# A change to a kernel

A Trainium2 kernel in Tile for eight cores. Each change is traced through the code before it is run; then its result is given, and at the end why.

## The inputs

From the reference program:

~~~python
kernel_name = 'mk_xattn_seq_d2_seqx_r2_630cf9'
~~~

The reference program's inputs, by name, type and shape, before any split over the cores:

~~~text
x: bfloat16 [32, 224, 512]
ctx_512: bfloat16 [32, 750, 256]
L0_xattn_Wq: bfloat16 [512, 512]
L0_xattn_bq: bfloat16 [512]
L0_xattn_Wk: bfloat16 [256, 512]
L0_xattn_bk: bfloat16 [512]
L0_xattn_Wv: bfloat16 [256, 512]
L0_xattn_bv: bfloat16 [512]
L0_xattn_gamma: bfloat16 [512]
L0_xattn_beta: bfloat16 [512]
L1_xattn_Wq: bfloat16 [512, 512]
L1_xattn_bq: bfloat16 [512]
L1_xattn_Wk: bfloat16 [256, 512]
L1_xattn_bk: bfloat16 [512]
L1_xattn_Wv: bfloat16 [256, 512]
L1_xattn_bv: bfloat16 [512]
L1_xattn_gamma: bfloat16 [512]
L1_xattn_beta: bfloat16 [512]
~~~

## The kernel

This version passes the check below.

~~~python
import math
import concourse.bass as bass
from concourse import mybir
from concourse.libnrt import (
    PhysicalAddress,
    get_dma_mask_from_physical,
    logical_to_physical_core_id,
)
from concourse.masks import make_identity
AF = mybir.ActivationFunctionType
ALU = mybir.AluOpType
BF = mybir.dt.bfloat16
F32 = mybir.dt.float32
PSUM = bass.MemoryType.PSUM
NB = 4
T = 224
TH = 112
M = 750
MP = 125
NJ = 6
E = 512
L = 256
SCALE = 1.0 / math.sqrt(E)
EPS = 1e-6
def input_shard_spec():
    b = (("core_a", "core_b", "hbm"), None, None)
    return {"x": b, "ctx_512": b}
def kernel(tc, ins, outs):
    nc = tc.nc
    out = outs[0]
    nc.scalar.preload_act_table_set("natural_log_exp_and_others")
    with (
        tc.tile_pool(name="const", bufs=1) as cp,
        tc.tile_pool(name="work", bufs=2) as wp,
        tc.tile_pool(name="ps", bufs=1, space=PSUM) as pp,
    ):
        wq, wk, wv, bkc, gb, bb = {}, {}, {}, {}, {}, {}
        W = {(l, n): ins[f"L{l}_xattn_{n}"][:] for l in (0, 1) for n in ("Wq", "Wk", "Wv", "bk", "bv", "gamma", "beta")}
        for l in (0, 1):
            wq[l] = cp.tile([128, 4, E], BF, name=f"wq{l}")
            wk[l] = cp.tile([128, 2, E], BF, name=f"wk{l}")
            wv[l] = cp.tile([128, 2, E], BF, name=f"wv{l}")
            bkc[l] = cp.tile([128, 4], BF, name=f"bkc{l}")
            gb[l] = cp.tile([TH, E], BF, name=f"gb{l}")
            bb[l] = cp.tile([TH, E], BF, name=f"bb{l}")
        gcol = cp.tile([128, 4], BF, name="gcol")
        xn = cp.tile([113, 2 * NB, E], BF, name="xn")
        yn = cp.tile([113, 2 * NB, E], BF, name="yn")
        cn = cp.tile([MP, NB, NJ, L], BF, name="cn")
        def load_w(l):
            nc.sync.dma_start(out=wk[l][:], in_=W[l, "Wk"].rearrange("(k p) e -> p k e", p=128))
            wqr = W[l, "Wq"].rearrange("(k p) e -> p k e", p=128)
            for k in range(0, 4, 2):
                nc.sync.dma_start(out=wq[l][:, k:k + 2, :], in_=wqr[:, k:k + 2, :])
            nc.sync.dma_start(out=bkc[l][:], in_=W[l, "bk"].rearrange("(k p) -> p k", p=128))
        def load_b(b):
            nc.sync.dma_start(out=xn[0:TH, 2 * b:2 * b + 2, :], in_=ins["x"][b].rearrange("(h p) e -> p h e", p=TH))
            nc.sync.dma_start(out=cn[:, b], in_=ins["ctx_512"][b].rearrange("(j p) l -> p j l", p=MP))
        with tc.manual_schedule(engines={mybir.EngineType.PE, mybir.EngineType.Activation, mybir.EngineType.DVE, mybir.EngineType.Pool}):
            wz = cp.tile([128, 512], BF, name="wz")
            nc.vector.memset(wz[:], 0.0)
            wps = pp.tile([128, 512], F32, name="tr", bufs=1)
            for _ in range(7):
                nc.tensor.matmul(wps[:], wz[:, 0:128], wz[:], start=True, stop=True)
            load_w(0)
            load_b(0)
            load_b(1)
            nc.sync.dma_start(out=wv[0][:], in_=W[0, "Wv"].rearrange("(k p) e -> p k e", p=128))
            nc.gpsimd.dma_start(out=xn[TH:113, :, :], in_=W[0, "bv"].unsqueeze(0).unsqueeze(0).to_broadcast([1, 2 * NB, E]))
            nc.gpsimd.dma_start(out=yn[TH:113, :, :], in_=W[1, "bv"].unsqueeze(0).unsqueeze(0).to_broadcast([1, 2 * NB, E]))
            nc.gpsimd.dma_start(out=gcol[:], in_=W[0, "gamma"].rearrange("(k p) -> p k", p=128))
            load_b(2)
            load_w(1)
            load_b(3)
            for l in (0, 1):
                if l == 1:
                    nc.sync.dma_start(out=wv[1][:], in_=W[1, "Wv"].rearrange("(k p) e -> p k e", p=128))
                nc.sync.dma_start(out=gb[l][:], in_=W[l, "gamma"].unsqueeze(0).to_broadcast([TH, E]))
                nc.sync.dma_start(out=bb[l][:], in_=W[l, "beta"].unsqueeze(0).to_broadcast([TH, E]))
            idn = cp.tile([128, 128], BF, name="idn")
            make_identity(nc, idn[:])
            ipat = cp.tile([113, 2, TH], BF, name="ipat")
            for h in range(2):
                nc.vector.tensor_copy(ipat[:, h, :], idn[0:113, 0:TH])
            ipat_fix = ipat
            epsc = cp.tile([128, 1], F32, name="epsc")
            nc.vector.memset(epsc[:], EPS)
            rz = [cp.tile([MP, NJ, 113], BF, name=f"rz{i}") for i in range(2)]
            for t in rz:
                nc.vector.memset(t[:], 0.0)
            ctxT = cp.tile([128, NB, 2, NJ, 128], BF, name="ctxT")
            xT = [cp.tile([128, 4, NB * T], BF, name=f"xT{l}") for l in (0, 1)]
            def tpose(dst, src, on_act):
                if on_act:
                    nc.scalar.activation(dst, src, AF.Copy)
                else:
                    nc.vector.tensor_copy(dst, src)
            A = [cp.tile([128, 4, L + 2], BF, name=f"A{l}") for l in (0, 1)]
            wT = {}
            gcolf = cp.tile([128, 4], F32, name="gcolf")
            banks = {"lg": 2, "qk": 1, "sp": 1, "pc": 1, "pr": 2, "tr": 1}
            def w_tk(l):
                wqT = wp.tile([128, 4, 4, 128], BF, name="wqT")
                wkT = wp.tile([128, 4, L + 1], BF, name="wkT")
                wT[l] = (wqT, wkT)
                tk = pp.tile([128, 4, L], BF, name="tr", bufs=1)
                for ft in range(4):
                    for lt in range(2):
                        nc.tensor.transpose(tk[:, ft, lt * 128:lt * 128 + 128], wk[l][:, lt, ft * 128:ft * 128 + 128], idn[:])
                def ev():
                    if l:
                        nc.vector.tensor_copy(wkT[:, :, 0:L], tk[:])
                    else:
                        nc.vector.tensor_copy(wkT[:, 0:2, 0:L], tk[:, 0:2, :])
                        nc.scalar.activation(wkT[:, 2:4, 0:L], tk[:, 2:4, :], AF.Copy)
                    if l:
                        evb()
                        nc.vector.tensor_copy(gcolf[:], gcol[:])
                def evb():
                    nc.vector.tensor_copy(wkT[:, :, L], bkc[l][:])
                return ev if l else (ev, evb)
            def w_tq(l, q, bank, on_act=False):
                wqT = wT[l][0]
                tq = pp.tile([128, 2, 4, 128], BF, name=bank, bufs=banks[bank])
                for i in range(2):
                    for ft in range(4):
                        et = 2 * q + i
                        nc.tensor.transpose(tq[:, i, ft, :], wq[l][:, et, ft * 128:ft * 128 + 128], idn[:])
                def ev():
                    if l:
                        tpose(wqT[:, 2 * q:2 * q + 2], tq[:], on_act)
                    else:
                        nc.vector.tensor_copy(wqT[:, 2 * q], tq[:, 0])
                        nc.scalar.activation(wqT[:, 2 * q + 1], tq[:, 1], AF.Copy)
                return ev
            def w_a(l, et, bank):
                wqT, wkT = wT[l]
                ap = pp.tile([128, 512], F32, name=bank, bufs=banks[bank])
                for ft in range(4):
                    nc.tensor.matmul(ap[:, 0:L + 1], wqT[:, et, ft, :], wkT[:, ft, :], start=(ft == 0), stop=(ft == 3))
                def ev():
                    if l == 0 and et % 2:
                        nc.vector.tensor_copy(A[l][:, et, 0:L + 1], ap[:, 0:L + 1])
                    elif l == 0:
                        nc.scalar.activation(A[l][:, et, 0:L + 1], ap[:, 0:L + 1], AF.Copy)
                    else:
                        nc.scalar.activation(A[l][:, et, 0:L + 1], ap[:, 0:L + 1], AF.Copy, scale=gcolf[:, et:et + 1])
                return ev
            def prep_x(b):
                t = pp.tile([128, 4, 2, TH], BF, name="tr", bufs=1)
                for h in range(2):
                    for et in range(4):
                        nc.tensor.transpose(t[:, et, h, :], xn[0:TH, 2 * b + h, et * 128:et * 128 + 128], idn[0:TH, 0:TH])
                return lambda: nc.vector.tensor_copy(xT[0][:, :, b * T:b * T + T], t[:].rearrange("p e h t -> p e (h t)"))
            def prep_c(b, lt, on_act, bank="tr"):
                t = pp.tile([128, 8, 128], BF, name=bank, bufs=banks[bank])
                for j in range(NJ):
                    nc.tensor.transpose(t[:, j, 0:MP], cn[:, b, j, lt * 128:lt * 128 + 128], idn[0:MP, 0:MP])
                return lambda: tpose(ctxT[:, b, lt, :, 0:MP], t[:, 0:NJ, 0:MP], on_act)
            class Step:
                def __init__(self, l, b):
                    self.l, self.b = l, b
                def q(self):
                    l, b = self.l, self.b
                    qk = pp.tile([128, 2, T], F32, name="qk", bufs=1)
                    for lt in range(2):
                        for et in range(4):
                            nc.tensor.matmul(qk[:, lt, :], A[l][:, et, lt * 128:lt * 128 + 128],
                                             xT[l][:, et, b * T:b * T + T], start=(et == 0), stop=(et == 3))
                    sp = pp.tile([128, 512], F32, name="sp", bufs=1)
                    for et in range(4):
                        nc.tensor.matmul(sp[:, 0:T], A[l][:, et, L:L + 1].to_broadcast([128, 128]), xT[l][:, et, b * T:b * T + T],
                                         start=(et == 0), stop=(et == 3))
                    self.qk_t, self.s_t = qk, sp
                def qev(self):
                    qk, sp = self.qk_t, self.s_t
                    self.qkT = wp.tile([128, 2, T], BF, name="qkT")
                    nc.scalar.activation(self.qkT[:], qk[:], AF.Copy)
                    self.sb = wp.tile([128, T], F32, name="sb")
                    nc.scalar.activation(self.sb[:], sp[:, 0:T], AF.Copy)
                    self.lo = wp.tile([MP, NJ, T], F32, name="lo")
                    self.nm = wp.tile([MP, NJ], F32, name="nm")
                    self.zs = wp.tile([MP, NJ], F32, name="zs")
                    self.P = wp.tile([MP, NJ, T], BF, name="P")
                    self.lg = {}
                def logits(self, jp):
                    lg = self.lg[jp] = pp.tile([MP, 2, 256], F32, name="lg", bufs=2)
                    for i in range(2):
                        j = 2 * jp + i
                        for lt in range(2):
                            nc.tensor.matmul(lg[:, i, 0:T], ctxT[:, self.b, lt, j, 0:MP], self.qkT[:, lt, :],
                                             start=(lt == 0), stop=(lt == 1))
                def ttr(self, j):
                    nc.vector.tensor_tensor_reduce(self.lo[:, j, :], self.lg[j // 2][:, j % 2, 0:T], self.sb[0:MP, :],
                                                   -SCALE, 3.0e38, op0=ALU.add, op1=ALU.min,
                                                   accum_out=self.nm[:, j:j + 1])
                def ex(self, j):
                    nc.scalar.activation(self.P[:, j, :], self.lo[:, j, :], AF.Exp, bias=self.nm[:, j:j + 1], scale=-1.0,
                                         accum_out=self.zs[:, j:j + 1])
                def rc(self, j0, j1):
                    if j0 == 0:
                        self.r = wp.tile([MP, NJ], F32, name="r")
                        self.rz = rz[self.b % 2]
                        self.cs_t = wp.tile([MP, NJ, L], BF, name="cs")
                    nc.vector.reciprocal(self.r[:, j0:j1], self.zs[:, j0:j1])
                def rzc(self):
                    nc.vector.tensor_copy(self.rz[:, :, TH], self.r[:])
                def cs(self, j, eng=nc.vector):
                    eng.tensor_scalar(self.cs_t[:, j, :], cn[:, self.b, j, :], self.r[:, j:j + 1], None, op0=ALU.mult)
                def p1(self, t0=0, t1=T, ident=False):
                    self.p1_t = pp.tile([128, 512], F32, name="sp" if t0 == 0 else "tr", bufs=1)
                    if t0 == 0:
                        self.lm = wp.tile([113, 2, TH], BF, name="lm")
                    for j in range(NJ):
                        nc.tensor.matmul(self.p1_t[0:113, t0:t1], self.rz[:, j, :], self.P[:, j, t0:t1],
                                         start=(j == 0), stop=(j == NJ - 1 and not ident))
                    if ident:
                        nc.tensor.matmul(self.p1_t[0:113, t0:t1], idn[0:TH, 0:113], idn[0:TH, 0:TH],
                                         start=False, stop=True)
                def lmev(self, t0=0, t1=T, on_act=False):
                    o, i = self.lm[:].rearrange("p h t -> p (h t)"), ipat[:].rearrange("p h t -> p (h t)")
                    if on_act:
                        nc.scalar.activation(o[:, t0:t1], self.p1_t[0:113, t0:t1], AF.Copy)
                    else:
                        nc.vector.tensor_tensor(o[:, t0:t1], self.p1_t[0:113, t0:t1], i[:, t0:t1], op=ALU.add)
                def pc(self, lt, js, t0=0, t1=T):
                    if not hasattr(self, "pc_t"):
                        self.pc_t = pp.tile([128, 2, T], F32, name="pc" if t0 == 0 else "qk", bufs=1)
                    if not hasattr(self, "pcT"):
                        self.pcT = wp.tile([128, 2, T], BF, name="pcT")
                    for j in js:
                        nc.tensor.matmul(self.pc_t[:, lt, t0:t1], self.cs_t[:, j, lt * 128:lt * 128 + 128],
                                         self.P[:, j, t0:t1], start=(j == 2 and (lt == 0 or t1 - t0 < T)),
                                         stop=(j == 5 and (lt == 1 or t1 - t0 < T)))
                def pcev(self, t0=0, t1=T):
                    nc.scalar.activation(self.pcT[:, :, t0:t1], self.pc_t[:, :, t0:t1], AF.Copy)
                def pr(self, h):
                    l, b = self.l, self.b
                    res = xn if l == 0 else yn
                    if h == 0:
                        self.st = wp.tile([TH, 2, 6], F32, name="st")
                        self.mv = wp.tile([TH, 2, 2], F32, name="mv")
                        self.rs_t = wp.tile([TH, 2], F32, name="rs")
                        self.nmr = wp.tile([TH, 2], F32, name="nmr")
                        self.n = wp.tile([TH, 2, E], BF, name="n")
                        self.prs = {}
                    pr = self.prs[h] = pp.tile([TH, E], F32, name="pr", bufs=2)
                    nc.tensor.matmul(pr[:], self.lm[:, h, :], res[:, 2 * b + h, :], start=True, stop=False)
                    for lt in range(2):
                        nc.tensor.matmul(pr[:], self.pcT[:, lt, h * TH:h * TH + TH], wv[l][:, lt, :],
                                         start=False, stop=(lt == 1))
                def bn(self, h):
                    nc.vector.bn_stats(self.st[:, h, :], self.prs[h][:])
                    nc.vector.bn_aggr(self.mv[:, h, :], self.st[:, h, :])
                def rs(self, h0=0, h1=2):
                    rs, mv = self.rs_t[:, h0:h1], self.mv[:, h0:h1]
                    nc.scalar.activation(rs, mv[:, :, 1], AF.Ln, bias=epsc[0:TH, :])
                    nc.scalar.activation(rs, rs, AF.Exp, scale=-0.5)
                def nmrc(self, h0=0, h1=2):
                    nc.vector.scalar_tensor_tensor(self.nmr[:, h0:h1], self.mv[:, h0:h1, 0], -1.0,
                                                   self.rs_t[:, h0:h1], op0=ALU.mult, op1=ALU.mult)
                def final1(self, h):
                    self.t = wp.tile([TH, E], BF, name="g")
                    for e in (slice(0, E // 2), slice(E // 2, E)):
                        nc.vector.scalar_tensor_tensor(self.t[:, e], self.prs[h][:, e], self.mv[:, h, 0:1],
                                                       gb[1][:, e], op0=ALU.subtract, op1=ALU.mult)
                def final2(self, h, e0, e1):
                    nc.vector.scalar_tensor_tensor(fin[self.b, h][:, e0:e1], self.t[:, e0:e1], self.rs_t[:, h:h + 1],
                                                   bb[1][:, e0:e1], op0=ALU.mult, op1=ALU.add)
                def norm(self, h):
                    nc.scalar.activation(self.n[:, h, :], self.prs[h][:], AF.Identity, bias=self.nmr[:, h:h + 1],
                                         scale=self.rs_t[:, h:h + 1])
                def ntr(self):
                    t = pp.tile([128, 4, 2, TH], BF, name="tr", bufs=1)
                    for h in range(2):
                        for et in range(4):
                            nc.tensor.transpose(t[:, et, h, :], self.n[:, h, et * 128:et * 128 + 128], idn[0:TH, 0:TH])
                    return lambda: nc.vector.tensor_copy(xT[1][:, :, self.b * T:self.b * T + T],
                                                         t[:].rearrange("p e h t -> p e (h t)"))
                def affine(self, h, eng):
                    g = wp.tile([TH, E], BF, name="g")
                    eng.tensor_tensor(g[:], self.n[:, h, :], gb[self.l][:], op=ALU.mult)
                    dst = yn[0:TH, 2 * self.b + h, :] if self.l == 0 else fin[self.b, h][:]
                    eng.tensor_tensor(dst, g[:], bb[self.l][:], op=ALU.add)
            pieces = {b: [(0, 0, E), (1, 0, E)] for b in range(NB)}
            pieces[NB - 1] = [(0, 0, E), (1, 0, E // 2), (1, E // 2, E)]
            recv = {(b, p): cp.tile([TH, 8, p[2] - p[1]], BF, name=f"recv{b}_{p[0]}_{p[1]}")
                    for b in range(NB) for p in pieces[b]}
            keys = list(recv)
            fin = {(b, h): cp.tile([TH, E], BF, name=f"fin{b}_{h}") for b in range(NB) for h in range(2)}
            def send(cc, b, pc):
                key = (b, pc)
                h, e0, e1 = pc
                src_t = fin[b, h][:, e0:e1]
                rv, sem = recv[key], cc.sems[keys.index(key)]
                for arm in tc.SwitchCoreId([mybir.EngineType.Pool, mybir.EngineType.SP], n=128):
                    me = arm.logical % 8
                    base = arm.logical - me
                    root = logical_to_physical_core_id(base, arm.node_id_4)
                    if me:
                        pa = PhysicalAddress.from_phys(root, node_id=arm.node_id_4)
                        cc.remote_dma(rv[:, me], src_t, remote_sem=sem, pid=pa.pnc,
                                      routing_id=pa.rid,
                                      dma_engine_mask=get_dma_mask_from_physical(arm.pa.phys, root))
                    else:
                        if key == keys[0]:
                            cc.wait_entry_barrier(synchronizes=[t[:] for t in recv.values()])
                        n_inc = 0
                        for k in range(1, 8):
                            src = logical_to_physical_core_id(base + k, arm.node_id_4)
                            n_inc += bin(get_dma_mask_from_physical(src, root)).count("1")
                        ov = out[:].rearrange("(r b) (h p) e -> p r b h e", b=NB, p=TH)
                        nc.sync.dma_start(out=ov[:, 0, b, h, e0:e1], in_=src_t)
                        cc.wait_inc(sem, n_inc, acquire=[rv[:]])
                        nc.sync.dma_start(out=ov[:, 1:8, b, h, e0:e1], in_=rv[:, 1:8])
            S = [Step(0, b) for b in range(NB)] + [Step(1, b) for b in range(NB)]
            ev_k = w_tk(0)
            ev_k[0]()
            ev0 = w_tq(0, 0, "pr")
            ev0()
            ev1 = w_tq(0, 1, "pr")
            ev1()
            ev_k[1]()
            ev = [w_a(0, 0, "qk"), w_a(0, 1, "pc")]
            ex0 = prep_x(0)
            for e in ev:
                e()
            ev = [w_a(0, 2, "lg"), w_a(0, 3, "lg")]
            ex0()
            for e in ev:
                e()
            ev = [prep_c(0, 0, False, "pr"), prep_c(0, 1, True, "pr")]
            S[0].q()
            for e in ev:
                e()
            S[0].qev()
            fill = {
                0: "x1 c10 c11 x2 c20 c21",
                1: "x3 tk tq0 tq1",
                2: "c30 c31 n0 a0,a1",
                3: "a2,a3 - n1",
                4: "- - n2",
                5: "- - n3",
            }
            def filler(w, k):
                bank = "pr" if k == 0 else "tr"
                if w[0] == "x":
                    return prep_x(int(w[1]))
                if w[0] == "c":
                    return prep_c(int(w[1]), int(w[2]), w == "c20", bank)
                if w[0] == "n":
                    return S[int(w[1])].ntr()
                if w == "tk":
                    return w_tk(1)
                if w[:2] == "tq":
                    return w_tq(1, int(w[2]), "tr")
                return w_a(1, int(w[1]), ("tr", "qk")[int(w[1]) % 2])
            with tc.collective(replica_groups=[list(range(8))], shared_outs=[t[:] for t in recv.values()],
                               sems=len(keys)) as cc:
                pend = []
                late = lambda: None
                for k in range(8):
                    nx = S[k]
                    pv = S[k - 1] if k >= 1 else None
                    qq = S[k + 1] if k + 1 < 8 else None
                    fl = fill.get(k, "").split()
                    def fpe():
                        w = fl.pop(0) if fl else "-"
                        if w != "-":
                            for u in w.split(","):
                                pend.append(filler(u, k))
                    def fev():
                        while pend:
                            pend.pop(0)()
                    if pv:
                        pv.lmev()
                    nx.logits(0)
                    nx.logits(1)
                    if not pv:
                        fpe()
                    for j in range(4):
                        if j == 2:
                            fev()
                        nx.ttr(j)
                        nx.ex(j)
                    nx.rc(0, 2)
                    nx.cs(0, nc.gpsimd)
                    nx.cs(1, nc.gpsimd)
                    late()
                    late = lambda: None
                    if pv:
                        pv.pr(0)
                    fpe()
                    nx.logits(2)
                    fev()
                    if k == 7:
                        pv.bn(0)
                        pv.rs(0, 1)
                    nx.ttr(4)
                    nx.ttr(5)
                    nx.ex(4)
                    nx.ex(5)
                    if k == 7:
                        pv.pr(1)
                        nx.rc(2, 4)
                        nx.cs(2)
                        nx.cs(3)
                        pv.final1(0)
                        nx.rc(4, 6)
                        nx.cs(4)
                        nx.cs(5)
                        nx.rzc()
                        pv.final2(0, 0, E)
                        send(cc, pv.b, pieces[pv.b][0])
                        warm = pp.tile([128, 512], F32, name="tr", bufs=1)
                        for _ in range(6):
                            nc.tensor.matmul(warm[:], wz[:, 0:128], wz[:], start=True, stop=True)
                        h0, h1 = (0, TH), (TH, T)
                        js = (2, 3, 0, 1, 4, 5)
                        pv.bn(1)
                        for lt in range(2):
                            nx.pc(lt, js, *h0)
                        nx.pcev(*h0)
                        nx.p1(*h0, ident=True)
                        nx.lmev(*h0, on_act=True)
                        pv.rs(1, 2)
                        pv.final1(1)
                        pv.final2(1, 0, E)
                        send(cc, pv.b, pieces[pv.b][1])
                        del nx.pc_t
                        nx.pc(0, js, *h1)
                        nx.pr(0)
                        nx.bn(0)
                        nx.pc(1, js, *h1)
                        nx.pcev(*h1)
                        nx.p1(*h1, ident=True)
                        nx.lmev(*h1, on_act=True)
                        nx.rs(0, 1)
                        nx.final1(0)
                        nx.final2(0, 0, E // 2)
                        nx.final2(0, E // 2, E)
                        send(cc, NB - 1, pieces[NB - 1][0])
                        nx.pr(1)
                        nx.bn(1)
                        nx.rs(1, 2)
                        nx.final1(1)
                        for p in pieces[NB - 1][1:]:
                            nx.final2(*p)
                            send(cc, NB - 1, p)
                        break
                    nx.rc(2, 4)
                    nx.cs(2)
                    nx.cs(3)
                    if pv:
                        pv.pr(1)
                    fpe()
                    fev()
                    if pv:
                        pv.bn(0)
                        pv.bn(1)
                    if qq:
                        qq.q()
                        qq.qev()
                    fpe()
                    split = pv and pv.l == 1
                    if split:
                        pv.rs(0, 1)
                        pv.nmrc(0, 1)
                    elif pv:
                        pv.rs()
                    nx.rc(4, 6)
                    nx.cs(4)
                    nx.cs(5)
                    nx.rzc()
                    if split:
                        pv.norm(0)
                        pv.rs(1, 2)
                    elif pv:
                        pv.nmrc()
                        pv.norm(0)
                    fev()
                    if split:
                        pv.affine(0, nc.vector)
                        pv.nmrc(1, 2)
                    for js in ((2, 3, 0, 1), (4, 5)):
                        for lt in range(2):
                            nx.pc(lt, js)
                    nx.pcev()
                    if pv:
                        pv.norm(1)
                    nx.p1()
                    fpe()
                    if not pv:
                        fev()
                        fpe()
                        fev()
                    assert not fl
                    if pv and pv.l == 1:
                        send(cc, pv.b, pieces[pv.b][0])
                        pv.affine(1, nc.gpsimd)
                        send(cc, pv.b, pieces[pv.b][1])
                    elif pv:
                        pv.affine(0, nc.gpsimd)
                        def late(pv=pv):
                            pv.affine(1, nc.gpsimd)
~~~

## The check

Each version is built for the chip and then run in the instruction-level simulator with its race detector on. The run must end, and the outputs must be finite and agree with the reference within bounds. A version can fail by a data race, a semaphore race, a deadlock, NaN or inf, wrong values, a read of memory that it has not written, or a refusal by the build. The simulator fills memory that was never written with NaN and refuses most reads of bytes that still belong to an earlier tile. Tile gives a tile its slot at its first write; tiles of one tag take their slots in the order in which the code first writes them, while other ready work may be reordered; a deadlock over slots is found when the kernel is built.

## Change 1, to the kernel above

~~~diff
--- before.py
+++ after.py
@@ -19,12 +19,13 @@
 MP = 125
 NJ = 6
 E = 512
+LS = 32
 L = 256
 SCALE = 1.0 / math.sqrt(E)
 EPS = 1e-6
 def input_shard_spec():
     b = (("core_a", "core_b", "hbm"), None, None)
-    return {"x": b, "ctx_512": b}
+    return {"x": b, "ctx_512": b, "L1_xattn_Wk": (("core_a", "core_b", "hbm"), None)}
 def kernel(tc, ins, outs):
     nc = tc.nc
     out = outs[0]
@@ -38,7 +39,7 @@
         W = {(l, n): ins[f"L{l}_xattn_{n}"][:] for l in (0, 1) for n in ("Wq", "Wk", "Wv", "bk", "bv", "gamma", "beta")}
         for l in (0, 1):
             wq[l] = cp.tile([128, 4, E], BF, name=f"wq{l}")
-            wk[l] = cp.tile([128, 2, E], BF, name=f"wk{l}")
+            wk[l] = cp.tile([128, 2, E] if l == 0 else [LS, E], BF, name=f"wk{l}")
             wv[l] = cp.tile([128, 2, E], BF, name=f"wv{l}")
             bkc[l] = cp.tile([128, 4], BF, name=f"bkc{l}")
             gb[l] = cp.tile([TH, E], BF, name=f"gb{l}")
@@ -48,7 +49,7 @@
         yn = cp.tile([113, 2 * NB, E], BF, name="yn")
         cn = cp.tile([MP, NB, NJ, L], BF, name="cn")
         def load_w(l):
-            nc.sync.dma_start(out=wk[l][:], in_=W[l, "Wk"].rearrange("(k p) e -> p k e", p=128))
+            nc.sync.dma_start(out=wk[l][:], in_=W[l, "Wk"].rearrange("(k p) e -> p k e", p=128) if l == 0 else W[l, "Wk"])
             wqr = W[l, "Wq"].rearrange("(k p) e -> p k e", p=128)
             for k in range(0, 4, 2):
                 nc.sync.dma_start(out=wq[l][:, k:k + 2, :], in_=wqr[:, k:k + 2, :])
@@ -95,29 +96,33 @@
                     nc.scalar.activation(dst, src, AF.Copy)
                 else:
                     nc.vector.tensor_copy(dst, src)
-            A = [cp.tile([128, 4, L + 2], BF, name=f"A{l}") for l in (0, 1)]
+            A0 = cp.tile([128, 4, L + 2], BF, name="A0")
+            a1own = cp.tile([128, 4, LS], BF, name="a1own")
+            a1s = cp.tile([128, 4, 2], BF, name="a1s")
+            a1all = cp.tile([128, 4, L], BF, name="a1all")
             wT = {}
-            gcolf = cp.tile([128, 4], F32, name="gcolf")
             banks = {"lg": 2, "qk": 1, "sp": 1, "pc": 1, "pr": 2, "tr": 1}
             def w_tk(l):
+                lw = (L, LS)[l]
                 wqT = wp.tile([128, 4, 4, 128], BF, name="wqT")
-                wkT = wp.tile([128, 4, L + 1], BF, name="wkT")
+                wkT = cp.tile([128, 4, lw + 1], BF, name=f"wkT{l}")
                 wT[l] = (wqT, wkT)
-                tk = pp.tile([128, 4, L], BF, name="tr", bufs=1)
+                tk = pp.tile([128, 4, lw], BF, name="tr", bufs=1)
                 for ft in range(4):
-                    for lt in range(2):
-                        nc.tensor.transpose(tk[:, ft, lt * 128:lt * 128 + 128], wk[l][:, lt, ft * 128:ft * 128 + 128], idn[:])
+                    for lt in range(2 - l):
+                        w = min(lw, 128)
+                        nc.tensor.transpose(tk[:, ft, lt * w:lt * w + w],
+                                            wk[l][:, lt, ft * 128:ft * 128 + 128] if l == 0 else wk[l][:, ft * 128:ft * 128 + 128],
+                                            idn[0:w, 0:w])
                 def ev():
                     if l:
-                        nc.vector.tensor_copy(wkT[:, :, 0:L], tk[:])
+                        nc.vector.tensor_copy(wkT[:, :, 0:lw], tk[:])
+                        evb()
                     else:
                         nc.vector.tensor_copy(wkT[:, 0:2, 0:L], tk[:, 0:2, :])
                         nc.scalar.activation(wkT[:, 2:4, 0:L], tk[:, 2:4, :], AF.Copy)
-                    if l:
-                        evb()
-                        nc.vector.tensor_copy(gcolf[:], gcol[:])
                 def evb():
-                    nc.vector.tensor_copy(wkT[:, :, L], bkc[l][:])
+                    nc.vector.tensor_copy(wkT[:, :, lw], bkc[l][:])
                 return ev if l else (ev, evb)
             def w_tq(l, q, bank, on_act=False):
                 wqT = wT[l][0]
@@ -133,19 +138,38 @@
                         nc.vector.tensor_copy(wqT[:, 2 * q], tq[:, 0])
                         nc.scalar.activation(wqT[:, 2 * q + 1], tq[:, 1], AF.Copy)
                 return ev
-            def w_a(l, et, bank):
-                wqT, wkT = wT[l]
+            def w_a(et, bank):
+                wqT, wkT = wT[0]
                 ap = pp.tile([128, 512], F32, name=bank, bufs=banks[bank])
                 for ft in range(4):
                     nc.tensor.matmul(ap[:, 0:L + 1], wqT[:, et, ft, :], wkT[:, ft, :], start=(ft == 0), stop=(ft == 3))
                 def ev():
-                    if l == 0 and et % 2:
-                        nc.vector.tensor_copy(A[l][:, et, 0:L + 1], ap[:, 0:L + 1])
-                    elif l == 0:
-                        nc.scalar.activation(A[l][:, et, 0:L + 1], ap[:, 0:L + 1], AF.Copy)
+                    if et % 2:
+                        nc.vector.tensor_copy(A0[:, et, 0:L + 1], ap[:, 0:L + 1])
                     else:
-                        nc.scalar.activation(A[l][:, et, 0:L + 1], ap[:, 0:L + 1], AF.Copy, scale=gcolf[:, et:et + 1])
+                        nc.scalar.activation(A0[:, et, 0:L + 1], ap[:, 0:L + 1], AF.Copy)
                 return ev
+            def w_a1(cc):
+                wqT, wkT = wT[1]
+                ap = pp.tile([128, 4, 64], F32, name="tr", bufs=1)
+                for et in range(4):
+                    for ft in range(4):
+                        nc.tensor.matmul(ap[:, et, 0:LS + 1], wqT[:, et, ft, :], wkT[:, ft, :],
+                                         start=(ft == 0), stop=(ft == 3))
+                def ev():
+                    g = gcol[:].unsqueeze(2)
+                    nc.vector.tensor_tensor(a1own[:], ap[:, :, 0:LS], g.to_broadcast([128, 4, LS]), op=ALU.mult)
+                    nc.vector.tensor_tensor(a1s[:, :, 0:1], ap[:, :, LS:LS + 1], g, op=ALU.mult)
+                    n = cc.remote_dma_broadcast_einops(a1all[:].rearrange("p t (r l) -> p t r l", r=8), a1own[:],
+                                                       remote_sem=cc.sems[len(keys)], repeat="R p t l -> S p t R l")
+                    cc.wait_inc(cc.sems[len(keys)], n, acquire=[a1all[:]])
+                return ev
+            def a_lhs(l, et, lt):
+                if l == 0:
+                    return A0[:, et, lt * 128:lt * 128 + 128]
+                return a1all[:, et, lt * 128:lt * 128 + 128]
+            def a_col(l, et):
+                return (A0[:, et, L:L + 1] if l == 0 else a1s[:, et, 0:1]).to_broadcast([128, 128])
             def prep_x(b):
                 t = pp.tile([128, 4, 2, TH], BF, name="tr", bufs=1)
                 for h in range(2):
@@ -165,11 +189,11 @@
                     qk = pp.tile([128, 2, T], F32, name="qk", bufs=1)
                     for lt in range(2):
                         for et in range(4):
-                            nc.tensor.matmul(qk[:, lt, :], A[l][:, et, lt * 128:lt * 128 + 128],
+                            nc.tensor.matmul(qk[:, lt, :], a_lhs(l, et, lt),
                                              xT[l][:, et, b * T:b * T + T], start=(et == 0), stop=(et == 3))
                     sp = pp.tile([128, 512], F32, name="sp", bufs=1)
                     for et in range(4):
-                        nc.tensor.matmul(sp[:, 0:T], A[l][:, et, L:L + 1].to_broadcast([128, 128]), xT[l][:, et, b * T:b * T + T],
+                        nc.tensor.matmul(sp[:, 0:T], a_col(l, et), xT[l][:, et, b * T:b * T + T],
                                          start=(et == 0), stop=(et == 3))
                     self.qk_t, self.s_t = qk, sp
                 def qev(self):
@@ -321,11 +345,11 @@
             ev1 = w_tq(0, 1, "pr")
             ev1()
             ev_k[1]()
-            ev = [w_a(0, 0, "qk"), w_a(0, 1, "pc")]
+            ev = [w_a(0, "qk"), w_a(1, "pc")]
             ex0 = prep_x(0)
             for e in ev:
                 e()
-            ev = [w_a(0, 2, "lg"), w_a(0, 3, "lg")]
+            ev = [w_a(2, "lg"), w_a(3, "lg")]
             ex0()
             for e in ev:
                 e()
@@ -336,9 +360,9 @@
             S[0].qev()
             fill = {
                 0: "x1 c10 c11 x2 c20 c21",
-                1: "x3 tk tq0 tq1",
-                2: "c30 c31 n0 a0,a1",
-                3: "a2,a3 - n1",
+                1: "tk tq0 tq1 x3",
+                2: "a c30 n0 c31",
+                3: "- - n1",
                 4: "- - n2",
                 5: "- - n3",
             }
@@ -354,9 +378,9 @@
                     return w_tk(1)
                 if w[:2] == "tq":
                     return w_tq(1, int(w[2]), "tr")
-                return w_a(1, int(w[1]), ("tr", "qk")[int(w[1]) % 2])
-            with tc.collective(replica_groups=[list(range(8))], shared_outs=[t[:] for t in recv.values()],
-                               sems=len(keys)) as cc:
+                return w_a1(cc)
+            with tc.collective(replica_groups=[list(range(8))], shared_outs=[t[:] for t in recv.values()] + [a1all[:]],
+                               sems=len(keys) + 1) as cc:
                 pend = []
                 late = lambda: None
                 for k in range(8):
~~~

### Trace

1. The diff, hunk by hunk.
 - `LS = 32`; `input_shard_spec` also splits `L1_xattn_Wk` on its rows over eight cores, 256/8 = 32.
 - `wk[1]` becomes `[LS, E]`; `load_w(1)` loads it unrearranged.
 - The `A` list goes; `A0`, `a1own` `[128,4,32]`, `a1s` `[128,4,2]` and `a1all` `[128,4,256]` come. `gcolf` goes.
 - `w_tk` takes width `lw` = 256 or 32; `wkT` moves to pool `cp`, one per layer; tag `tr` holds a `[128,4,lw]` tile.
 - `w_a` serves layer 0 only. New `w_a1(cc)`: one `tr` tile `[128,4,64]` F32, sixteen matmuls, two vector products, a broadcast and a wait on semaphore `cc.sems[len(keys)]`.
 - `q` reads through `a_lhs` and `a_col`.
 - The setup calls lose the layer argument.
 - `fill` rows 1, 2 and 3 are changed: 1 and 2 are reordered, and row 3 loses `a2,a3`.
 - The filler dispatch returns `w_a1(cc)`; the collective shares `a1all` too and has one more semaphore.

2. Layer 1 shapes. `W[1,"Wk"]` is `[32,512]` on a core and `wk[1]` is `[32,512]`. `range(2 - l)` gives lt = 0 only, and w = min(32,128) = 32. Each transpose takes `wk[l][:, ft*128:ft*128+128]` on 32 partitions with `idn[0:32, 0:32]` into `tk[:, ft, 0:32]`, 128 partitions by 32. All four ft are filled, and the copy `wkT[:, :, 0:lw]` reads just those. `evb` writes column 32. For l = 0, w = 128 and two lt, as before. This closes.

3. The PSUM tile of `w_a1` is 4 × 64 × 4 = 1024 bytes, inside one bank. Could four groups in one bank spoil each other? The Trainium skill's PSUM page says that a starting matmul clears the written-bits of the whole bank, but not the data. Group et ends with ft = 3 before group et+1 starts on the same in-order queue, so no open sum is cleared. Each group writes columns 0..32; `ev` reads 0:32 and 32:33. Closed.

4. The vector products read `ap` from PSUM as the only PSUM tensor input, with `gcol` in SBUF as the other, and write bf16 to SBUF. `g` is `[128,4,1]`, broadcast to `[128,4,32]`; for `a1s[:, :, 0:1]` shapes agree at `[128,4,1]`. `a_col` reads only `a1s[:, et, 0:1]`, so the unwritten second column is not read. Scaling by gamma of layer 0 replaces the `scale=gcolf[...]` of the old `w_a`. Closed.

5. The broadcast: each core sends `a1own` into slot r of `a1all` viewed as `p t (r l)` with r = 8 and l = 32, 256 columns in all. `cc.wait_inc(..., n, acquire=[a1all[:]])` follows. Every core sends before it waits, so no circle between cores is visible. The semaphore index is `len(keys)`, and `sems=len(keys) + 1`, so it is not shared with the `send` calls. How the builder orders the entry of peers before these remote writes is not in the printed lines; `a1all` is in `shared_outs` as the receive tiles are. No finding rests on that.

6. First readers of `a1all`: `S[4].q()`, called as `qq.q()` in trip k = 3. `w_a1` is the first filler of k = 2 and its `ev` runs in the `fev()` after `nx.logits(2)` of k = 2. The acquire precedes the read in code order. Closed.

7. Filler timing for row 1, `"tk tq0 tq1 x3"`. With `pv` set a trip before k = 7 has four `fpe()` calls: after `pv.pr(0)`, after `pv.pr(1)`, after `qq.qev()`, and after `nx.p1()`. `fev()` follows the first three within the trip (after `logits(2)`, at once, after `norm(0)`). The fourth is followed only by `if not pv:`, so its evacuation stays in `pend` until the next trip's `if j == 2: fev()`.
 - tk, tq0 and tq1 are evacuated in k = 1, before `w_a1` in k = 2.
 - x3 is the fourth: its transposes are issued at the end of k = 1, and its copy to `xT[0][:, :, 672:896]` waits for j = 2 of k = 2. Its reader `S[3].q()` is `qq.q()` later in k = 2. In time; closed.

8. Row 2, `"a c30 n0 c31"`.
 - a: evacuated after `logits(2)` of k = 2.
 - c30: evacuated at the second `fev()`, writing `ctxT[:, 3, 0, :, 0:MP]`.
 - n0: third slot, as before; `S[0].n` was completed by `norm(1)` in k = 1, and `fev()` after `norm(0)` writes `xT[1]` for b = 0.
 - c31: fourth slot. `prep_c(3, 1, ...)` issues its transposes into `tr` after `nx.p1()` of k = 2, and the lambda that writes `ctxT[:, 3, 1, 0:6, 0:125]` stays in `pend`.

9. Is that copy before the first read of those bytes? At k = 3, `nx = S[3]`, b = 3. Code order is `pv.lmev()`, `nx.logits(0)`, `nx.logits(1)`, then the j loop, where `fev()` runs only at j = 2. `logits(0)` issues `nc.tensor.matmul(lg[:, i, 0:T], ctxT[:, self.b, lt, j, 0:MP], ...)` for lt = 0 and 1, j = 0 and 1; `logits(1)` does j = 2 and 3. The lt = 1 reads are of `ctxT[:, 3, 1, 0:4, 0:125]`, whose only writer is the pending lambda. In the old row, `"c30 c31 n0 a0,a1"`, c31 was second and was flushed by the `fev()` directly after.

10. Might something else have filled these bytes? `ctxT` comes from `cp.tile` in a pool with `bufs=1`; no memset touches it, unlike `rz`. Only `prep_c` writes it, one (b, lt) each, and c31 is the sole call for (3, 1). Might Tile make the matmul wait for the later copy? Dependencies follow the trace order: the copy is traced after the read, so it gets a write-after-read edge and waits for the matmuls, never the reverse. PE and DVE are in `manual_schedule`, so their order stays as written. The edge also rules out a race here.

11. So the read is certain on every core and schedule. `ctxT` is the only tile of its tag in `cp`, which is opened first and held to the end, so no stale owner is involved: the bytes hold the fill, NaN. The matmul puts NaN into `lg` for j = 0..3 of S[3]; `ttr` and `ex` carry it to `lo`, `P` and `zs`, and from there into batch 3 of layer 1.

12. Remaining places. k = 3's `"- - n1"` needs nothing from `a2,a3`, which no longer exist. The `tr` tile of c31 is evacuated at j = 2 of k = 3, before n1 takes the tag, so there is no slot cycle. SBUF shrinks: one 2064-byte `A` is replaced by 256 + 16 + 2048, while `wk[1]` halves and the `wkT` pair falls from 4112 to 2056 + 264 bytes.

13. Weighing: the sharding, PSUM groups and broadcast close as far as the lines show. The one certain fault is the move of c31 to the last slot of row 2, behind the logits of S[3]. Its cause is a read before the write, and since the bytes lie in a live tile and the simulator marks them by NaN fill, the forecast is that NaN appears in the logits of batch 3 first; a report worded as an unwritten read is the nearest alternative.

Verdict before the run: it produces NaN or inf (chance of passing: 4 in 100).

### Result

The version read memory that it had not written, or went out of bounds.

~~~text
concourse.bass_interp.WorkerFailure: Worker process crashed during simulation: 1 (exit code 1), 2 (exit code 1), 3 (exit code 1), 4 (exit code 1), 5 (exit code 1), 6 (exit code 1), 7 (exit code 1), 8 (exit code 1)
Worker 1 raised RuntimeError: Attempt to read data for sbuf tensor ctxT_171 (id: 28) accessed memory that's uninitialized
(The other workers' errors are in this exception's `raised`, and on stderr.)
~~~

## Trying a fix

Steps 8 to 11 found it: worker 1's `ctxT_171` is `ctxT`, uninitialized at `[:, 3, 1]` because row 2 puts `c31` fourth. A repair must flush `c31` within trip 2. Swapping it with `n0`, whose first reader `S[4].q()` comes later, keeps `a` first.

~~~diff
--- before.py
+++ after.py
@@ -362,5 +362,5 @@
                 0: "x1 c10 c11 x2 c20 c21",
                 1: "tk tq0 tq1 x3",
-                2: "a c30 n0 c31",
+                2: "a c30 c31 n0",
                 3: "- - n1",
                 4: "- - n2",
~~~

`c31` is now flushed after `pv.norm(0)` in trip 2, ahead of trip 3's logits. `n0` is flushed at j = 2 of trip 3, before `S[4].q()` reads `xT[1]`; its transposes precede the first write of `S[2].n`, and `tr` is free again before `n1`. The remaining risk is a second fault in the broadcast, such as entry ordering or slice order, which the crash may have hidden. It weighs less than the closed fault. Chance of passing: 84 in 100.

The patched version passed the check.

The pass confirms that flushing `c31` inside trip 2 cures the fault, with the sharding and broadcast kept; the patched version was not run on a chip. The sentence before the run that a repair "must flush `c31` within trip 2" is stricter than the rule: a flush traced anywhere before the first logits of trip 3 would be in time. The swap gives up `n0`'s flush in trip 2: that copy now waits for j = 2 of trip 3, nearer to `S[4].q()`. By the printed order, `"c30 c31 n0 a"` would also be in time, but no run tested it.

## Why change 1 failed

The deciding rule is trace order: a copy traced after a read can only be ordered behind it. Before the change `c31` stood second in row 2, so the `fev()` directly after its `fpe()` traced the copy in the middle of trip 2, ahead of the logits of S[3] at the start of trip 3.

A chip would be harmed too (not run): the matmuls would multiply leftover SBUF bytes and give wrong logits for batch 3.

The trace in hindsight. The trace reached the real cause, but the forecast of how it shows was wrong: NaN was expected, while the simulator refused the read itself. Steps 7 to 10 decided it.

Step 11 is false in "The matmul puts NaN into `lg`" and in the spread of that NaN through `ttr` and `ex` into layer 1: the run stopped at the read with an error instead. Step 13 is false in "NaN appears in the logits of batch 3 first"; it named the true report only as the nearest alternative.

Step 5 left the peers' entry to unprinted lines. The patched version keeps the broadcast and passes, so the check has no objection there. The byte counts of step 12 recompute correctly.

To carry over. When work is moved between slots of a software pipeline with deferred copies, find the flush that follows each slot and check that it is traced before the first read of what it writes, in whichever trip that read stands. A read of a plane never written inside a tile already in use was reported here as an uninitialized read, not as NaN.
